# A change to a kernel

A Trainium2 kernel in raw Bass. Each change is traced through the code before it is run; then its result is given, and at the end why.

## The inputs

From the reference program:

~~~python
kernel_name = 'mk_lm_tower_d1_tok_ids512_r4_6e5a39'
~~~

The reference program's inputs, by name, type and shape:

~~~text
x: int32 [2, 1024]
mask_BS_i1_0: int32 [2, 1024]
itok_BS_0_999: int32 [2, 1024]
itok_BS_0_63: int32 [2, 1024]
mask_BS_i0_1: int32 [2, 1024]
mask_BS_b0_1: bool [2, 1024]
L0_tok_emb: float32 [128, 192]
L0_tok_Wq: float32 [2, 192, 192]
L0_tok_bq: float32 [2, 192]
L0_tok_Wk: float32 [2, 192, 192]
L0_tok_bk: float32 [2, 192]
L0_tok_Wv: float32 [2, 192, 192]
L0_tok_bv: float32 [2, 192]
L0_tok_Wo: float32 [2, 192, 192]
L0_tok_bo: float32 [2, 192]
L0_tok_W1: float32 [2, 768, 192]
L0_tok_b1: float32 [2, 768]
L0_tok_W2: float32 [2, 192, 768]
L0_tok_b2: float32 [2, 192]
L0_tok_g1: float32 [2, 192]
L0_tok_beta1: float32 [2, 192]
L0_tok_g2: float32 [2, 192]
L0_tok_beta2: float32 [2, 192]
L0_tok_gf: float32 [192]
L0_tok_betaf: float32 [192]
L0_tok_Wc: float32 [128, 192]
L0_tok_bc: float32 [128]
L0_attn_decay_logit: float32 [128]
L0_attn_W_out: float32 [128, 128]
L0_attn_b_out: float32 [128]
L0_attn_conv_w: float32 [128, 1, 5]
L0_attn_conv_b: float32 [128]
L0_attn_ln1_g: float32 [128]
L0_attn_ln1_b: float32 [128]
L0_attn_ln2_g: float32 [128]
L0_attn_ln2_b: float32 [128]
L0_attn_W1: float32 [256, 128]
L0_attn_b1: float32 [256]
L0_attn_W2: float32 [128, 256]
L0_attn_b2: float32 [128]
L0_ffn_Wg: float32 [128, 8]
L0_ffn_bg: float32 [8]
L0_ffn_W1: float32 [8, 128, 512]
L0_ffn_b1: float32 [8, 512]
L0_ffn_W2: float32 [8, 512, 128]
L0_ffn_b2: float32 [8, 128]
~~~

## The kernel

This version passes the check below. Parts that the changes do not touch are left out, as marked.

~~~python
from contextlib import ExitStack
import numpy as np
import concourse.bass as bass
from concourse import mybir
ALU = mybir.AluOpType
ACT = mybir.ActivationFunctionType
AX = mybir.AxisListType
F32 = mybir.dt.float32
BF16 = mybir.dt.bfloat16
F16 = mybir.dt.float16
I32 = mybir.dt.int32
U8 = mybir.dt.uint8
P = 128
B, T = 2, 1024
NB = T // P
CH = 512
NC = T // CH
BPC = CH // P
L, D, H, FF = 2, 192, 12, 768
DH = D // H
DLO, DHI = P, D - P
DM = 128
HID = 256
KC = 5
E, EH = 8, 512
EPS = 1e-5
# ... lines 27 to 35 left out
K_ALL = 103
VW = 3 * DH + 1
# ... lines 38 to 43 stand in the diff
ROW = U - LEAD
# ... lines 45 to 51 stand in the diff
        work_sems = []
        def sem(name, work=True):
            s = ctx.enter_context(nc.semaphore(name))
            if work:
                work_sems.append(s)
            return s
        ps = [ctx.enter_context(nc.psum_tensor(f"bank{i}", [P, CH], F32)) for i in range(8)]
# ... lines 59 to 79 left out
        idf = sb("idf", [P, P], F32)
# ... lines 81 to 83 left out
        colc = sb("colc", [P, 4], F32)
        bm = sb("bm", [P, D], F32)
        ones = sb("ones", [P, P], F32)
        onesb = sb("onesb", [P, P], BF16)
        epst = sb("epst", [P, 1], F32)
# ... lines 89 to 93 left out
        q0s = sb("q0s", [P, H, H], BF16)
# ... lines 95 to 114 left out
        cst = sb("cst", [P, NB, 6], F32)
        cmv = sb("cmv", [P, 2, NB, 2], F32)
        cve = sb("cve", [P, 2, NB], F32)
        crs = sb("crs", [P, 2, NB], F32)
        zt = sb("zt", [P, 2, D], F32)
# ... lines 120 to 126 left out
        ab1s = sb("ab1s", [P, 2], F32)
        aw2s = sb("aw2s", [P, 2, DM], F32)
# ... lines 129 to 140 stand in the diff
                return layers.enter_context(nc.sbuf_tensor(name, shape, dt))
            stack = lsb("stack", [P, 2 * H, T], BF16)
            nat = lsb("nat", [P, NB, 2 * H, NPIECE], BF16)
            p32 = lsb("p32", [P, RING, 3 * P], F32)
            p1 = lsb("p1", [P, RING, 3 * P], F16)
            p2 = lsb("p2", [P, RING, 3 * P], F16)
# ... lines 147 to 154 stand in the diff
                return retention.enter_context(nc.sbuf_tensor(name, [P, width], F32))[:, :]
            x1 = rsb("x1", T)
            st = rsb("st", T)
# ... lines 158 to 166 stand in the diff
        padw = (ata[0:1, :], atb[0:1, :])
        arrive = sem("arrive", False)
        go = sem("go", False)
# ... lines 170 to 175 stand in the diff
        kb_out = sem("kb_out")
        rows_in = sem("rows_in")
# ... lines 178 to 233 left out
        z_ready = sem("z_ready")
        z_mm = sem("z_mm")
        ln_out = sem("ln_out")
# ... lines 237 to 241 left out
        c_stats = sem("c_stats")
# ... lines 243 to 245 left out
        g_ready = sem("g_ready")
        lg_mm = sem("lg_mm")
# ... lines 248 to 265 stand in the diff
        ROUNDS = 1 + L + 1
        class Link:
            def __init__(self, eng, own):
                self.eng, self.own, self.count = eng, own, 0
            def link(self, ins):
                self.count += 1
                ins.then_inc(self.own, 1)
                self.eng.wait_ge(self.own, self.count)
            def mark(self, ins):
                self.count += 1
                ins.then_inc(self.own, 1)
                return self.count
            def restart(self):
                self.count = 0
# ... lines 280 to 301 left out
        def blk(n, k=1):
            return slice(n * P, (n + k) * P)
# ... lines 304 to 307 left out
        consts = [
            (idf[:, :], ident), (bandf[:, :, :], band), (colc[:, :], cols), (embs[:, :], emb),
            (lfa[:, :], lnf[0:DLO, :]), (lfb[0:DHI, :], lnf[DLO:D, :]),
# ... lines 311 to 317 stand in the diff
        @block.sync
        def _(sp):
            def load_qkv(l):
                w = wqkv[bass.ds(l, 1), :, :].rearrange("o k n -> (o k) n")
                sp.dma_start(wqa[:, :], w[0:DLO, :]).then_inc(wqkv_in, 16)
                sp.dma_start(wqb[0:DHI + 1, :], w[DLO:D + 1, :]).then_inc(wqkv_in, 16)
            def load_rest(l):
# ... lines 325 to 329 left out
                for dst, src in ((woa[:, :], o[0:DLO, :]), (wob[0:DHI + 1, :], o[DLO:D + 1, :]),
# ... lines 331 to 334 left out
                    sp.dma_start(dst, src).then_inc(wrest_in, 16)
            for dst, src in consts[:early]:
                sp.dma_start(dst, src).then_inc(const_in, 16)
            sp.wait_ge(const_in, 16 * len(consts))
            sp.sem_inc(setup, 1)
            sp.wait_ge(setup, 5)
            with sp.Fori(0, B) as b:
                sp.dma_start(idsi, x[bass.ds(b, 1), :].to_broadcast([P, T])).then_inc(ids_in, 16)
                sp.dma_start(padu[:, :], pad[bass.ds(b, 1), :]).then_inc(pad_in, 16)
                load_qkv(0)
                sp.wait_ge(ids_in, 16)
                sp.wait_ge(wqkv_in, 32)
                end_round(sp, b * ROUNDS)
                with sp.Fori(0, L) as l:
                    sp.dma_start(stack[R_BIAS:R_MAX, 0:H, :].rearrange("p h t -> p (h t)"), qrows).then_inc(rows_in, 16)
                    sp.dma_start(stack[R_MAX:K_ALL, H:2 * H, :].rearrange("p h t -> p (h t)"), krows).then_inc(rows_in, 16)
                    for h in range(H):
                        sp.dma_start(stack[R_BIAS:R_MAX, H + h, :], kbrow[0:1, :, :]).then_inc(kb_out, 16)
                    load_rest(l)
                    for n in range(NB):
                        sp.wait_ge(mt_copied, n + 1)
# ... lines 356 to 358 left out
                    sp.wait_ge(m_in[0], 48 * NB // 2)
                    sp.wait_ge(m_in[1], 48 * NB // 2)
                    load_qkv(1 - l)
# ... lines 362 to 382 stand in the diff
                                            pattern=[[1, D]], channel_multiplier=-DH))
            ch.link(nc.gpsimd.affine_select(out=bm[:, :], in_=bm[:, :], compare_op=ALU.is_ge, fill=0.0, base=DH - 1,
# ... lines 385 to 394 left out
            def rstd_of_half(j, w, c):
                cb = slice(c * BPC, (c + 1) * BPC)
                pool.wait_ge(c_stats, j + 1)
# ... lines 398 to 400 left out
            with pool.Fori(0, B) as b:
                end_round(pool, b * ROUNDS, True)
                with pool.Fori(0, L) as l:
# ... lines 404 to 406 left out
                    for s in range(U + 18):
                        u = s - 1
                        if 0 <= u < U and u % SHARE != SHARE - 1:
# ... lines 410 to 413 left out
                            nc.gpsimd.tensor_tensor(p2[:, u % RING, 0:w], p32[:, u % RING, 0:w], p1[:, u % RING, 0:w],
                                                    ALU.subtract).then_inc(p2_pool, 1)
                        n, r = divmod(s, H)
                        for g, at in ((0, 4), (1, 10)):
                            if r == at and n < NB:
# ... lines 419 to 425 left out
                                nc.gpsimd.tensor_tensor(
                                    pvt[:, g, 0, :, :], v0b[:, half(g), :],
                                    eg[:, n % 4, half(g)].unsqueeze(2).to_broadcast([P, HH, DH]),
                                    ALU.mult).then_inc(pvg_ready, 1)
# ... lines 430 to 443 left out
                    rstd_of(j)
                sg.meet()
# ... lines 446 to 453 stand in the diff
            for dst, src in consts[early:]:
                act.dma_start(dst, src).then_inc(const_in, 16)
# ... lines 456 to 462 stand in the diff
                act.wait_ge(z_mm, j + 1)
                bank = ps[4 + j % 2]
                for i, (d, (g, o)) in enumerate(zip(dst, gb)):
                    ins = nc.scalar.activation(d, bank[0:d.shape[0], i * P:(i + 1) * P], ACT.Identity, bias=o, scale=g)
                ins.then_inc(ln_out, 1)
            def norm_out_d(n):
                act.wait_ge(z_mm, NB + n + 1)
                nc.scalar.activation(xn[:, 2 + n * P:2 + (n + 1) * P], ps[4 + n % 2][:, 0:P], ACT.Identity,
                                     bias=l12[:, 1:2], scale=l12[:, 0:1]).then_inc(ln_out, 1)
            with act.Fori(0, B) as b:
# ... lines 473 to 477 left out
                with act.Fori(0, L) as l:
                    sg.restart()
                    for n in range(NB):
                        act.wait_ge(qk_mm, n + 1)
                        nc.scalar.activation(nat[:, n, :, 0:DH],
                                             ps[n % 2][:, 0:2 * D].rearrange("p (h d) -> p h d", d=DH),
                                             ACT.Copy).then_inc(qk_p1, 1)
                        act.wait_ge(v_mm, n + 1)
                        nc.scalar.activation(vst[:, n, :, 0:DH],
                                             ps[2 + n % 2][:, 0:D].rearrange("p (h d) -> p h d", d=DH),
                                             ACT.Copy).then_inc(v_p1, 1)
# ... lines 489 to 491 left out
                        nc.scalar.activation(nat[:, n, H:2 * H, K_ROWS[1][0]:K_ROWS[1][0] + DH], r[:, H:2 * H, :],
                                             ACT.Copy).then_inc(qk_p2, 1)
                        act.wait_ge(v_res, n + 1)
                        nc.scalar.activation(vst[:, n, :, DH:2 * DH],
                                             resv[:, n % 2, :].rearrange("p (h d) -> p h d", d=DH),
                                             ACT.Copy).then_inc(v_p2, 1)
                    for k in range(0, 2 * H, 2):
                        act.wait_ge(tr_mm, k + 1)
                        nc.scalar.activation(stack[0:NPIECE, k, :], psb[4 + k % 4][0:NPIECE, :],
                                             ACT.Copy).then_inc(ev_act, 1)
# ... lines 502 to 542 left out
                    for kind, i in SEQ_C:
# ... lines 544 to 548 left out
                        if kind == "hid":
                            act.wait_ge(h_mm, i + 1)
                            c, m = divmod(i, FF // P)
                            if c:
                                act.wait_ge(y_mm, NB + BPC)
                            nc.scalar.activation(hid[:, m, :], ps[6 + i % 2][:, :], ACT.Relu).then_inc(h_relu, 1)
# ... lines 555 to 560 left out
                nc.scalar.activation(dcol[:, 1:2], dcol[:, 0:1], ACT.Exp, scale=-1.0).then_inc(act_own, 1)
                sg.meet()
                for c in range(NC):
                    act.wait_ge(h_sums, c + 1)
                    nc.scalar.activation(h0[:, c * CH:(c + 1) * CH], ps[c][:, :], ACT.Copy).then_inc(h0_kept, 1)
# ... lines 566 to 568 left out
                for n in range(NB):
                    act.wait_ge(z_mm, 2 * NB + n + 1)
                    nc.scalar.activation(ht[:, blk(n)], ps[4 + n % 2][:, 0:P], ACT.Identity, bias=l12[:, 3:4],
                                         scale=l12[:, 2:3]).then_inc(ln_out, 1)
                sg.meet()
                for i in range(NC * 2):
                    c, m = divmod(i, 2)
                    act.wait_ge(g_mm, i + 1)
                    nc.scalar.activation(gl[:, m * T + c * CH:m * T + (c + 1) * CH], ps[6 + i % 2][:, :], ACT.Gelu,
                                         bias=ab1s[:, m:m + 1]).then_inc(g_ready, 1)
                for n in range(NB):
# ... lines 580 to 601 stand in the diff
            sg = Stages(dve)
            dve.wait_ge(const_in, 16 * len(consts))
            for k in range(KC):
                nc.vector.tensor_scalar(diag[:, k, :], idf[:, :], cw[:, k:k + 1], None, ALU.mult)
            dve.drain().then_inc(setup, 1)
            dve.wait_ge(setup, 5)
            def stats(j, src, wait=True):
                if wait:
                    dve.wait_ge(y_mm, j + 1)
                ch.link(nc.vector.bn_stats(stt_[:, j % 4, :], src))
                nc.vector.bn_aggr(mv[:, j % 4, :], stt_[:, j % 4, :]).then_inc(y_stats, 1)
            def normed(j, src, dst):
# ... lines 614 to 621 stand in the diff
                ch.restart()
                dve.wait_ge(ids_in, 16)
                nc.vector.tensor_scalar(oneh, idsi, colc[:, 0:1], None, ALU.is_equal).then_inc(onehot_ready, 1)
# ... lines 625 to 632 left out
                with dve.Fori(0, L) as l:
# ... lines 634 to 636 left out
                    nc.vector.tensor_scalar(wqb[0:DHI + 1, 0:D], wqb[0:DHI + 1, 0:D], 0.25, None,
                                            ALU.mult).then_inc(glob_ready, 1)
                    for n in range(NB):
# ... lines 640 to 642 left out
                        nc.vector.tensor_tensor(r, heads(ps[n % 2][:, 0:2 * D]), nat[:, n, :, 0:DH],
                                                ALU.subtract).then_inc(qk_res, 1)
                        dve.wait_ge(v_p1, n + 1)
                        nc.vector.tensor_tensor(rv, heads(ps[2 + n % 2][:, 0:D]), vst[:, n, :, 0:DH],
                                                ALU.subtract).then_inc(v_res, 1)
# ... lines 648 to 651 left out
                        for t, rows, rr in ((q, Q_ROWS, r[:, 0:H, :]), (k, K_ROWS, r[:, H:2 * H, :])):
                            a, c, d = rows[1][0], rows[1][1], rows[2][0]
                            nc.vector.tensor_copy(t[:, :, c:c + DH], t[:, :, a:a + DH])
                            ins = nc.vector.tensor_tensor(t[:, :, d:d + DH], rr, t[:, :, a:a + DH], ALU.subtract)
# ... lines 656 to 668 left out
                    for s in range(-LEAD, U + 18):
                        v, u = s + LEAD, s - 1
                        if s == -LEAD + 2:
                            dve.wait_ge(v0_mm, 1)
                            for g in range(2):
# ... lines 674 to 677 left out
                                ins = nc.vector.tensor_tensor(v0b[:, half(g), :], pv[:, :, 0:DH], v0t[:, 1, half(g), :],
# ... lines 679 to 695 left out
                        if s == U + 4:
                            dve.wait_ge(og_mm, 1)
                            for g in range(2):
                                v_ = ps[1 - g][0:H, 0:HH * VW].rearrange("p (h w) -> p h w", w=VW)
                                for i in range(3):
                                    ins = nc.vector.tensor_tensor(
# ... lines 702 to 792 left out
                def half_stats(w, c, src):
                    for n in range(c * BPC, (c + 1) * BPC):
                        ins = nc.vector.bn_stats(cst[:, n, :], src[:, blk(n)])
                    ch.link(ins)
                    for n in range(c * BPC, (c + 1) * BPC):
                        ins = nc.vector.bn_aggr(cmv[:, w, n, :], cst[:, n, :])
                    ins.then_inc(c_stats, 1)
                def c_normed(w, n, src, dst):
                    return nc.vector.tensor_scalar(dst, src[:, blk(n)], cmv[:, w, n, 0:1], crs[:, w, n:n + 1],
                                                   ALU.subtract, ALU.mult)
# ... lines 803 to 811 left out
                for n in range(NB):
                    dve.wait_ge(c_rstd, NC + n // BPC + 1)
                    if n >= 2:
                        dve.wait_ge(z_mm, NB + n - 1)
                    c_normed(1, n, x1, zt[:, n % 2, 0:DM]).then_inc(z_ready, 1)
                sg.meet()
                ch.link(nc.vector.tensor_scalar(d1, xn[:, 2:2 + T], dcol[:, 2:3], None, ALU.mult))
                nc.vector.tensor_tensor_scan(st, dcol[:, 3:4].to_broadcast([P, T]), d1, 0.0, ALU.mult,
                                             ALU.add).then_inc(s_ready, 1)
                for k in range(NB + 1):
# ... lines 822 to 825 left out
                    if k >= 1:
                        n = k - 1
                        if n >= 2:
                            dve.wait_ge(z_mm, 2 * NB + n - 1)
                        normed(NB + n, x1[:, blk(n)], zt[:, n % 2, 0:DM]).then_inc(z_ready, 1)
                sg.meet()
                for c in range(NC):
# ... lines 833 to 845 stand in the diff
                ch.link(nc.vector.tensor_reduce(gs[:, 0, :], gt[:, 0, :, :], AX.X, ALU.max))
                top = gs[:, 0, :].unsqueeze(2).to_broadcast([P, NB, E])
                nc.vector.tensor_tensor(gt[:, 1, :, :], gt[:, 0, :, :], top, ALU.subtract).then_inc(lg_sub, 1)
                ch.link(nc.vector.tensor_tensor(gt[:, 3, :, :], gt[:, 0, :, :], top, ALU.is_equal))
                for e in range(E):
                    ins = nc.vector.tensor_scalar(gt[:, 4, :, e], gt[:, 3, :, e], float(E - e), None, ALU.mult)
                ch.link(ins)
# ... lines 853 to 888 stand in the diff
            mm = nc.tensor.matmul
            pe.wait_ge(const_in, 16 * len(consts))
            pe.drain().then_inc(setup, 1)
            pe.wait_ge(setup, 5)
            def ln_transpose(j, zc, width):
                pe.wait_ge(z_ready, zc + 1)
                if zc >= 2:
                    pe.wait_ge(ln_out, zc - 1)
                bank = ps[4 + zc % 2]
                ins = nc.tensor.transpose(bank[:, 0:P], zt[:, zc % 2, 0:P], idf[:, :])
                if width > P:
                    ins = nc.tensor.transpose(bank[0:width - P, P:2 * P], zt[:, zc % 2, P:width], idf[:, :])
                ins.then_inc(z_mm, 1)
            with pe.Fori(0, B) as b:
# ... lines 903 to 908 left out
                with pe.Fori(0, L) as l:
# ... lines 910 to 1046 left out
                    for kind, i in SEQ_C:
# ... lines 1048 to 1068 left out
                        if kind == "hid":
# ... lines 1070 to 1073 left out
                            cs = slice(c * CH, (c + 1) * CH)
# ... lines 1075 to 1104 left out
                for n in range(NB + 2):
                    if n < NB:
                        y = ps[n % 4][:, 0:DM]
                        if n >= 4:
                            pe.wait_ge(z_ready, 2 * NB + n - 3)
                            convolve(n)
                        mm(y, st[:, blk(n)], wos[:, :], start=False, stop=False)
                        mm(y, ones[0:2, :], bo2s[:, :], start=False, stop=True).then_inc(y_mm, 1)
# ... lines 1113 to 1121 left out
                for n in range(NB):
# ... lines 1123 to 1125 left out
                    y = ps[c][:, blk(n % BPC)]
                    for m in range(2):
                        mm(y, gl[:, m * T + n * P:m * T + (n + 1) * P], aw2s[:, m, :], start=m == 0, stop=False)
                    ins = mm(y, ones[0:1, :], ab2s[:, :], start=False, stop=True)
# ... lines 1130 to 1178 stand in the diff
        seq.append(("y", i))
        if i >= 1:
# ... lines 1181 to 1201 left out
def kernel(**inputs):
# ... lines 1203 to 1213 left out
        return _np.concatenate([w, r], axis=1)
    def row(v):
        return v.reshape(1, -1)
    def columns(*vs):
        return _np.stack(vs, axis=-1)
    p, q = _np.arange(P)[:, None], _np.arange(P)[None, :]
    low = _np.where(q < p, BAND_OUT, 0.0).astype(_np.float32)
    high = _np.where(q > p, BAND_OUT, 0.0).astype(_np.float32)
    cols = _np.zeros((P, 4), _np.float32)
    cols[:, 0] = _np.arange(P)
    cols[0:NPIECE, 1] = 1.0
# ... lines 1225 to 1230 stand in the diff
        "w2": _np.transpose(g[t + "W2"], (0, 2, 1)),
        "rw": _np.stack([_np.concatenate([eye, g[t + "b2"][l][None, :]]) for l in range(L)]),
# ... lines 1233 to 1235 left out
        "ident": _np.eye(P, dtype=_np.float32), "band": _np.stack([low, high], axis=1), "cols": cols,
        "decay": g[a + "decay_logit"].reshape(-1, 1), "convw": g[a + "conv_w"].reshape(DM, KC),
        "wout": g[a + "W_out"].T, "bo2": _np.stack([g[a + "b_out"], g[a + "conv_b"]]),
        "ln12": columns(*(g[a + n] for n in ("ln1_g", "ln1_b", "ln2_g", "ln2_b"))),
# ... lines 1240 to 1247 stand in the diff
    nc = _bacc.Bacc("TRN2", target_bir_lowering=False, num_devices=1)
    held, args = {}, []
    for name, v in arrays.items():
        v = _np.ascontiguousarray(v)
# ... lines 1252 to 1258 left out
~~~

## The check

Each version is built for the chip and then run in the instruction-level simulator with its race detector on. The run must end, and the outputs must be finite and agree with the reference within bounds. A version can fail by a data race, a semaphore race, a deadlock, NaN or inf, wrong values, a read of memory that it has not written, or a refusal by the build. The simulator fills memory that was never written with NaN and refuses most reads of bytes that still belong to an earlier tile. The race detector takes semaphore waits and drains, with what follows from them, as order. Queue order serves between TensorE's matmuls and transposes, except in the row-tile case below; on another engine it does not order a compute instruction's write after an earlier compute instruction's read, whatever the distance. It also counts as data races, when nothing orders them, two engines on one PSUM bank and 32-partition quadrant, reads included; two matmuls from different row tiles of one tiling mode into one bank and quadrant; and two Pool instructions in which different Q7 cores both read or both write the same 16 partitions, the cores being counted from each operand's start partition. A wait on an engine's compute instruction covers its earlier compute instructions. Most reads of SBUF or PSUM bytes last written under another tensor's name are refused, padding included.

## Change 1, to the kernel above

~~~diff
--- before.py
+++ after.py
@@ -38,6 +38,19 @@
 HH = H // 2
 LEAD = 24
 PV_LAG = 4
+NT = (B * T + E * (P - 1)) // P
+REGION = B * T
+ROWS = E * REGION + NT * P
+RW = 2 * DM + 2
+NO_TOKEN = float(1 << 30)
+XBUF, OBUF = 4, 4
+RT_BEFORE, RT_BASE = 0, P
+RT_AGAIN = RT_BASE + E
+RT_STARTS = RT_AGAIN + E * NB
+RT_TILE = RT_STARTS + B * NB
+RT_E = RT_TILE + NT
+RT_TOKEN = RT_E + E
+RT_WIDTH = RT_TOKEN + NB
 SHARE = 6
 RING = 6
 U = NB * H
@@ -45,7 +58,7 @@
 def window(n):
     return [m for m in (n - 1, n, n + 1) if 0 <= m < NB]
 def program(nc, x, pad, emb, wqkv, wo, w1, w2, rw, lnl, lnf, wc, ident, band, cols, decay, convw, wout, bo2,
-            ln12, aw1, ab1, aw2, ab2, wg, bg, mw1, mb1, mw2, mb2, qrows, krows, out):
+            ln12, aw1, ab1, aw2, ab2, wg, bg, mw1, mb1, mw2, mb2, route, qrows, krows, out):
     with ExitStack() as ctx:
         def sb(name, shape, dt):
             return ctx.enter_context(nc.sbuf_tensor(name, shape, dt))
@@ -129,12 +142,20 @@
         ab2s = sb("ab2s", [1, DM], F32)
         wgs = sb("wgs", [P, E], F32)
         bgs = sb("bgs", [1, E], F32)
-        mb1s = sb("mb1s", [P, E, EH // P], F32)
-        mb2s = sb("mb2s", [P, E], F32)
-        rowe = sb("rowe", [E, E, P], BF16)
+        rts = sb("rts", [P, RT_WIDTH], F32)
+        before = rts[:, RT_BEFORE:RT_BEFORE + P]
+        base_of = rts[:, RT_BASE:RT_BASE + E]
+        again = rts[:, RT_AGAIN:RT_AGAIN + E * NB]
+        starts = rts[:, RT_STARTS:RT_STARTS + B * NB]
+        tile_no = rts[:, RT_TILE:RT_TILE + NT]
+        e_no = rts[:, RT_E:RT_E + E]
+        token = rts[:, RT_TOKEN:RT_TOKEN + NB]
         gt = sb("gt", [P, 6, NB, E], F32)
         gs = sb("gs", [P, 4, NB], F32)
-        selt = sb("selt", [E, T], BF16)
+        seen = sb("seen", [P, E], F32)
+        rk = sb("rk", [P, 4, E * NB], F32)
+        slotf = sb("slotf", [P, NB], F32)
+        slot = sb("slot", [P, NB], I32)
         xn = sb("xn", [P, T + KC - 1], F32)
         with ExitStack() as layers:
             def lsb(name, shape, dt):
@@ -147,8 +168,7 @@
             hid = lsb("hid", [P, FF // P, CH], F32)
         h0 = sb("h0", [P, T], F32)
         xm = sb("xm", [P, T], F32)
-        acc = sb("acc", [P, T], F32)
-        mw1s = sb("mw1s", [P, E, EH], F32)
+        trow = sb("trow", [P, NB, RW], F32)
         mw2s = sb("mw2s", [P, E, EH // P, DM], F32)
         with ExitStack() as retention:
             def rsb(name, width):
@@ -158,9 +178,20 @@
             d1 = rsb("d1", T)
             gl = rsb("gl", 2 * T)
             ht = rsb("ht", T)
-        ehs = sb("ehs", [P, 2, EH // P, CH], F32)
-        ey = sb("ey", [P, 2, CH], F32)
-        mask = sb("mask", [P, 2, CH], BF16)
+        xt = sb("xt", [P, XBUF, RW], F32)
+        w1t = sb("w1t", [P, XBUF, EH], F32)
+        b1t = sb("b1t", [P, XBUF, EH // P], F32)
+        b2t = sb("b2t", [P, XBUF, DM], F32)
+        xtt = sb("xtt", [P, 2, P], F32)
+        eht = sb("eht", [P, 2, EH // P, P], F32)
+        yt = sb("yt", [P, 2, DM], F32)
+        ot = sb("ot", [P, OBUF, DM], F32)
+        tiles = sb("tiles", [P, 4, E], F32)
+        tmp = sb("tmp", [P, NT * E], F32)
+        tof = sb("tof", [P, 4, NT], F32)
+        toi = sb("toi", [P, 3, NT], I32)
+        dest = sb("dest", [P, NT], I32)
+        xs = nc.dram_tensor("xs", [ROWS, RW], F32, kind="Internal").ap()
         idsi = hid[:, 0:2, :].rearrange("p a b -> p (a b)").bitcast(I32)
         oneh = hid[:, 2:4, :].rearrange("p a b -> p (a b)")
         pfull = hid[0:H, 0:4, :].rearrange("p (i a) b -> p i (a b)", i=2)
@@ -170,6 +201,18 @@
         spare = sem("spare", False)
         const_in = sem("const_in", False)
         setup = sem("setup", False)
+        scattered = sem("scattered", False)
+        table_ready = sem("table_ready", False)
+        moe_own = sem("moe_own", False)
+        xt_in = [sem(f"xt_in{i}", False) for i in range(XBUF)]
+        xt_mm = sem("xt_mm", False)
+        xt_copied = sem("xt_copied", False)
+        e_mm = sem("e_mm", False)
+        e_relu = sem("e_relu", False)
+        ey_mm = sem("ey_mm", False)
+        o_ready = sem("o_ready", False)
+        dest_ready = sem("dest_ready", False)
+        o_out = [sem(f"o_out{i}", False) for i in range(OBUF)]
         stage = sem("stage")
         ids_in = sem("ids_in")
         pad_in = sem("pad_in")
@@ -248,18 +291,8 @@
         lg_sub = sem("lg_sub")
         lg_exp = sem("lg_exp")
         sel_ready = sem("sel_ready")
-        st_mm = sem("st_mm")
-        st_copied = sem("st_copied")
-        ey_masked = sem("ey_masked")
-        mask_mm = sem("mask_mm")
-        mask_copied = sem("mask_copied")
-        o_mm = sem("o_mm")
-        e_mm = sem("e_mm")
-        e_relu = sem("e_relu")
-        ey_mm = sem("ey_mm")
-        acc_done = sem("acc_done")
-        o_ready = sem("o_ready")
-        o_out = sem("o_out")
+        rank_mm = sem("rank_mm")
+        slot_ready = sem("slot_ready")
         mw_in = sem("mw_in")
         first, last = min(s.num for s in work_sems), max(s.num for s in work_sems)
         assert last - first + 1 == len(work_sems)
@@ -311,7 +344,7 @@
             (wca[:, :], wc[0:DLO, :]), (wcb[0:DHI + 1, :], wc[DLO:D + 1, :]),
             (dcol[:, 0:1], decay), (cw[:, :], convw), (wos[:, :], wout), (bo2s[:, :], bo2),
             (l12[:, :], ln12), (aw1s[:, :], aw1), (ab1s[:, :], ab1), (aw2s[:, :, :], aw2), (ab2s[:, :], ab2),
-            (wgs[:, :], wg), (bgs[:, :], bg), (mb1s[:, :, :], mb1), (mb2s[:, :], mb2),
+            (wgs[:, :], wg), (bgs[:, :], bg), (rts[:, :], route),
         ]
         early = 10
         block = ctx.enter_context(nc.Block())
@@ -362,21 +395,32 @@
                     sp.wait_ge(wqkv_in, 32)
                     sp.wait_ge(wrest_in, 128)
                     end_round(sp, b * ROUNDS + 1 + l)
-                sp.dma_start(mw1s[:, :, :], mw1).then_inc(mw_in, 16)
                 sp.dma_start(mw2s[:, :, :, :], mw2).then_inc(mw_in, 16)
-                for n in range(NB):
-                    sp.wait_ge(o_ready, n + 1)
-                    sp.dma_start(out[bass.ds(b, 1), blk(n), :].rearrange("o p m -> (o p) m"),
-                                 h0[:, blk(n)]).then_inc(o_out, 16)
-                sp.wait_ge(o_out, 16 * NB)
-                sp.wait_ge(mw_in, 32)
+                sp.wait_ge(mw_in, 16)
                 end_round(sp, b * ROUNDS + 1 + L)
+            sp.wait_ge(scattered, 16 * B * NB)
+            sp.wait_ge(table_ready, 1)
+            for i in range(NT):
+                e = sp.value_load(toi[0:1, 0, i:i + 1], min_val=0, max_val=E - 1)
+                row = sp.value_load(toi[0:1, 1, i:i + 1], min_val=0, max_val=ROWS - P)
+                if i >= XBUF:
+                    sp.wait_ge(xt_mm, i - XBUF + 1)
+                    sp.wait_ge(e_relu, i - XBUF + 1)
+                    sp.wait_ge(o_ready, i - XBUF + 1)
+                    sp.wait_ge(dest_ready, i - XBUF + 1)
+                sp.dma_start(xt[:, i % XBUF, :], xs[bass.ds(row, P), :]).then_inc(xt_in[i % XBUF], 16)
+                sp.dma_start(w1t[:, i % XBUF, :],
+                             mw1[bass.ds(e, 1), :, :].rearrange("o k n -> (o k) n")).then_inc(xt_in[i % XBUF], 16)
+                sp.dma_start(b1t[:, i % XBUF, :],
+                             mb1[bass.ds(e, 1), :, :].rearrange("o k n -> (o k) n")).then_inc(xt_in[i % XBUF], 16)
+                sp.dma_start(b2t[:, i % XBUF, :],
+                             mb2[bass.ds(e, 1), :].to_broadcast([P, DM])).then_inc(xt_in[i % XBUF], 16)
         @block.gpsimd
         def _(pool):
             ch = Link(pool, pool_own)
             sg = Stages(pool)
             for t, value in ((xb[DHI:DHI + 1, :], 1.0), (atb[DHI:DHI + 1, :], 1.0), (ones[:, :], 1.0), (onesb[:, :], 1.0),
-                             (q0s[:, :, :], 0.0), (epst[:, :], EPS), (xn[:, :], 0.0), (bm[:, :], 1.0),
+                             (q0s[:, :, :], 0.0), (epst[:, :], EPS), (xn[:, :], 0.0), (bm[:, :], 1.0), (seen[:, :], 0.0),
                              (vst[:, :, :, 3 * DH:VW], 1.0)):
                 ch.link(nc.gpsimd.memset(t, value))
             ch.link(nc.gpsimd.affine_select(out=bm[:, :], in_=bm[:, :], compare_op=ALU.is_ge, fill=0.0, base=0,
@@ -446,8 +490,22 @@
                 for c in range(NC):
                     rstd_of_half(2 * NC + c, 0, c)
                 sg.meet()
+                pool.wait_ge(slot_ready, 1)
+                for n in range(NB):
+                    nc.gpsimd.indirect_dma_start(
+                        out=xs[:, :], out_offset=bass.IndirectOffsetOnAxis(ap=slot[:, n:n + 1], axis=0),
+                        in_=trow[:, n, :], in_offset=None).then_inc(scattered, 16)
                 sg.meet()
                 end_round(pool, b * ROUNDS + 1 + L, True)
+            flat = out.rearrange("b t m -> (b t) m")
+            for i in range(NT):
+                pool.wait_ge(dest_ready, i + 1)
+                pool.wait_ge(o_ready, i + 1)
+                nc.gpsimd.indirect_dma_start(
+                    out=flat, out_offset=bass.IndirectOffsetOnAxis(ap=dest[:, i:i + 1], axis=0),
+                    in_=ot[:, i % OBUF, :], in_offset=None, bounds_check=B * T - 1, oob_is_err=False).then_inc(o_out[i % OBUF], 16)
+            for i in range(OBUF):
+                pool.wait_ge(o_out[i], 16 * ((NT - 1 - i) // OBUF + 1))
         @block.scalar
         def _(act):
             sg = Stages(act)
@@ -456,7 +514,6 @@
             act.wait_ge(const_in, 16 * len(consts))
             nc.scalar.activation(idb[:, :], idf[:, :], ACT.Copy)
             nc.scalar.activation(bandb[:, :, :], bandf[:, :, :], ACT.Copy)
-            nc.scalar.activation(rowe[:, :, :], idf[0:E, 0:E].unsqueeze(2).to_broadcast([E, E, P]), ACT.Copy)
             act.drain().then_inc(setup, 1)
             act.wait_ge(setup, 5)
             def norm_out(j, k, dst, gb):
@@ -580,22 +637,18 @@
                     act.wait_ge(z_mm, 3 * NB + n + 1)
                     nc.scalar.activation(xm[:, blk(n)], ps[4 + n % 2][:, 0:P], ACT.Copy).then_inc(ln_out, 1)
                 sg.meet()
-                for k in range(E * NC):
-                    if k == 1:
-                        act.wait_ge(lg_sub, 1)
-                        nc.scalar.activation(gt[:, 2, :, :], gt[:, 1, :, :], ACT.Exp).then_inc(lg_exp, 1)
-                        act.wait_ge(st_mm, 1)
-                        nc.scalar.activation(selt[:, 0:CH], ps[2][0:E, :], ACT.Copy)
-                        nc.scalar.activation(selt[:, CH:T], ps[3][0:E, :], ACT.Copy).then_inc(st_copied, 1)
-                    if k >= 2:
-                        act.wait_ge(ey_mm, k - 1)
-                    for m in range(EH // P):
-                        i = k * (EH // P) + m
-                        act.wait_ge(e_mm, i + 1)
-                        nc.scalar.activation(ehs[:, k % 2, m, :], ps[4 + i % 4][:, :], ACT.Relu,
-                                             bias=mb1s[:, k // NC, m:m + 1]).then_inc(e_relu, 1)
+                act.wait_ge(lg_sub, 1)
+                nc.scalar.activation(gt[:, 2, :, :], gt[:, 1, :, :], ACT.Exp).then_inc(lg_exp, 1)
                 sg.meet()
                 end_round(act, b * ROUNDS + 1 + L)
+            for i in range(NT):
+                act.wait_ge(e_mm, i + 1)
+                if i >= 2:
+                    act.wait_ge(ey_mm, i - 1)
+                for m in range(EH // P):
+                    ins = nc.scalar.activation(eht[:, i % 2, m, :], ps[2 + i % 2][:, blk(m)], ACT.Relu,
+                                               bias=b1t[:, i % XBUF, m:m + 1])
+                ins.then_inc(e_relu, 1)
         @block.vector
         def _(dve):
             ch = Link(dve, dve_own)
@@ -614,8 +667,6 @@
                 dve.wait_ge(y_rstd, j + 1)
                 return nc.vector.tensor_scalar(dst, src, mv[:, j % 4, 0:1], rstd[:, j % 4:j % 4 + 1],
                                                ALU.subtract, ALU.mult)
-            def chunk(t, j):
-                return t[:, (j % NC) * CH:(j % NC + 1) * CH]
             def heads(t):
                 return t.rearrange("p (h d) -> p h d", d=DH)
             with dve.Fori(0, B) as b:
@@ -833,13 +884,19 @@
                     cs = slice(c * CH, (c + 1) * CH)
                     dve.wait_ge(mlp_mm, c + 1)
                     ch.link(nc.vector.tensor_tensor(x1[:, cs], ps[c][:, :], x1[:, cs], ALU.add))
-                    ch.link(nc.vector.tensor_tensor(h0[:, cs], h0[:, cs], x1[:, cs], ALU.add))
-                    half_stats(0, c, h0)
+                    ch.link(nc.vector.tensor_tensor(trow[:, c * BPC:(c + 1) * BPC, DM:2 * DM],
+                                                    h0[:, cs].rearrange("p (n m) -> p n m", m=DM),
+                                                    x1[:, cs].rearrange("p (n m) -> p n m", m=DM), ALU.add))
+                    for n in range(c * BPC, (c + 1) * BPC):
+                        ins = nc.vector.bn_stats(cst[:, n, :], trow[:, n, DM:2 * DM])
+                    ch.link(ins)
+                    for n in range(c * BPC, (c + 1) * BPC):
+                        ins = nc.vector.bn_aggr(cmv[:, 0, n, :], cst[:, n, :])
+                    ins.then_inc(c_stats, 1)
                 for n in range(NB):
                     dve.wait_ge(c_rstd, 2 * NC + n // BPC + 1)
-                    if n >= 2:
-                        dve.wait_ge(z_mm, 3 * NB + n - 1)
-                    c_normed(0, n, h0, zt[:, n % 2, 0:DM]).then_inc(z_ready, 1)
+                    nc.vector.tensor_scalar(trow[:, n, 0:DM], trow[:, n, DM:2 * DM], cmv[:, 0, n, 0:1], crs[:, 0, n:n + 1],
+                                            ALU.subtract, ALU.mult).then_inc(z_ready, 1)
                 sg.meet()
                 dve.wait_ge(lg_mm, 1)
                 ch.link(nc.vector.tensor_copy(gt[:, 0, :, :], ps[0][:, 0:NB * E].rearrange("p (n e) -> p n e", e=E)))
@@ -853,36 +910,75 @@
                 ch.link(nc.vector.tensor_reduce(gs[:, 1, :], gt[:, 4, :, :], AX.X, ALU.max))
                 nc.vector.tensor_tensor(gt[:, 5, :, :], gt[:, 4, :, :],
                                         gs[:, 1, :].unsqueeze(2).to_broadcast([P, NB, E]), ALU.is_equal).then_inc(sel_ready, 1)
-                for k in range(E * NC + 2):
-                    if k >= 2 + NC:
-                        j = k - 2
-                        dve.wait_ge(ey_masked, j + 1)
-                        if j >= 2 * NC:
-                            dve.wait_ge(acc_done, j - 2 * NC + 1)
-                        nc.vector.tensor_tensor(chunk(acc, j), ey[:, j % 2, :], chunk(acc, j), ALU.add).then_inc(acc_done, 1)
-                    if k == 0:
-                        dve.wait_ge(lg_exp, 1)
-                        ch.link(nc.vector.tensor_reduce(gs[:, 2, :], gt[:, 2, :, :], AX.X, ALU.add))
-                        ch.link(nc.vector.reciprocal(gs[:, 3, :], gs[:, 2, :]))
-                    if 1 <= k <= E * NC:
-                        j = k - 1
-                        dve.wait_ge(mask_mm, j + 1)
-                        if j >= 2:
-                            dve.wait_ge(ey_masked, j - 1)
-                        if j >= 2 + NC:
-                            dve.wait_ge(acc_done, j - 2 - NC + 1)
-                        nc.vector.tensor_copy(mask[:, j % 2, :], ps[2 + j % 2][:, :]).then_inc(mask_copied, 1)
-                        dve.wait_ge(mask_copied, j + 1)
-                        dve.wait_ge(ey_mm, j + 1)
-                        nc.vector.scalar_tensor_tensor(ey[:, j % 2, :] if j >= NC else chunk(acc, j), ps[j % 2][:, :],
-                                                       mb2s[:, j // NC:j // NC + 1], mask[:, j % 2, :],
-                                                       ALU.add, ALU.mult).then_inc(ey_masked, 1)
-                for n in range(NB):
-                    dve.wait_ge(o_mm, n // BPC + 1)
-                    nc.vector.scalar_tensor_tensor(h0[:, blk(n)], ps[4 + n // BPC][:, blk(n % BPC)], gs[:, 3, n:n + 1],
-                                                   h0[:, blk(n)], ALU.mult, ALU.add).then_inc(o_ready, 1)
+                by_e = "p (e n) -> p e n"
+                nc.vector.tensor_copy(trow[:, :, 2 * DM + 1].bitcast(I32), token)
+                dve.wait_ge(lg_exp, 1)
+                ch.link(nc.vector.tensor_reduce(gs[:, 2, :], gt[:, 2, :, :], AX.X, ALU.add))
+                nc.vector.reciprocal(trow[:, :, 2 * DM], gs[:, 2, :])
+                dve.wait_ge(rank_mm, 1)
+                inside = ps[1][:, 0:NB * E].rearrange("p (n e) -> p e n", e=E)
+                counts = ps[1][:, NB * E:2 * NB * E].rearrange("p (n e) -> p e n", e=E)
+                cnt, cum, at = (rk[:, i, :].rearrange(by_e, n=NB) for i in range(3))
+                ch.link(nc.vector.tensor_copy(cnt, counts))
+                ch.link(nc.vector.tensor_tensor(rk[:, 3, 0:E], cnt[:, :, 0], seen[:, :], ALU.add))
+                ch.link(nc.vector.tensor_tensor(at, inside, cnt, ALU.subtract))
+                ch.link(nc.vector.tensor_copy(cnt[:, :, 0], rk[:, 3, 0:E]))
+                ch.link(nc.vector.tensor_tensor_scan(rk[:, 1, :], again, rk[:, 0, :], 0.0, ALU.mult, ALU.add))
+                ch.link(nc.vector.tensor_tensor(at, at, cum, ALU.add))
+                ch.link(nc.vector.tensor_tensor(at, at, base_of.unsqueeze(2).to_broadcast([P, E, NB]), ALU.add))
+                ch.link(nc.vector.tensor_tensor(at, at, gt[:, 5, :, :].rearrange("p n e -> p e n"), ALU.mult))
+                ch.link(nc.vector.tensor_reduce(slotf[:, :], rk[:, 2, :].rearrange("p (e n) -> p n e", n=NB), AX.X, ALU.add))
+                nc.vector.tensor_copy(seen[:, :], cum[:, :, NB - 1])
+                nc.vector.tensor_scalar(token, token, float(T), None, ALU.add)
+                nc.vector.tensor_copy(slot[:, :], slotf[:, :]).then_inc(slot_ready, 1)
                 sg.meet()
                 end_round(dve, b * ROUNDS + 1 + L)
+            mo = Link(dve, moe_own)
+            over = tmp[:, 0:E * B * NB].rearrange("p (e k) -> p e k", e=E)
+            mo.link(nc.vector.tensor_tensor(over, seen[:, :].unsqueeze(2).to_broadcast([P, E, B * NB]),
+                                            starts.unsqueeze(1).to_broadcast([P, E, B * NB]), ALU.is_gt))
+            mo.link(nc.vector.tensor_reduce(tiles[:, 0, :], over, AX.X, ALU.add))
+            mo.link(nc.vector.memset(tiles[:, 3, :], 1.0))
+            mo.link(nc.vector.tensor_tensor_scan(tiles[:, 1, :], tiles[:, 3, :], tiles[:, 0, :], 0.0, ALU.mult, ALU.add))
+            mo.link(nc.vector.tensor_tensor(tiles[:, 2, :], tiles[:, 1, :], tiles[:, 0, :], ALU.subtract))
+            by_tile = tmp[:, :].rearrange("p (i e) -> p i e", e=E)
+            def each_tile(t):
+                return t.unsqueeze(2).to_broadcast([P, NT, E])
+            def each_e(t):
+                return t.unsqueeze(1).to_broadcast([P, NT, E])
+            mo.link(nc.vector.tensor_tensor(by_tile, each_tile(tile_no), each_e(tiles[:, 1, :]), ALU.is_ge))
+            mo.link(nc.vector.tensor_reduce(tof[:, 0, :], by_tile, AX.X, ALU.add))
+            mo.link(nc.vector.tensor_scalar(tof[:, 0, :], tof[:, 0, :], float(E - 1), None, ALU.min))
+            mo.link(nc.vector.tensor_copy(toi[:, 0, :], tof[:, 0, :]))
+            mo.link(nc.vector.tensor_tensor(by_tile, each_tile(tof[:, 0, :]), each_e(e_no), ALU.is_equal))
+            mo.link(nc.vector.tensor_tensor(by_tile, by_tile, each_e(tiles[:, 2, :]), ALU.mult))
+            mo.link(nc.vector.tensor_reduce(tof[:, 1, :], by_tile, AX.X, ALU.add))
+            mo.link(nc.vector.tensor_tensor(tof[:, 1, :], tile_no, tof[:, 1, :], ALU.subtract))
+            mo.link(nc.vector.tensor_scalar(tof[:, 1, :], tof[:, 1, :], float(P), None, ALU.mult))
+            mo.link(nc.vector.scalar_tensor_tensor(tof[:, 2, :], tof[:, 0, :], float(REGION), tof[:, 1, :], ALU.mult, ALU.add))
+            nc.vector.tensor_copy(toi[:, 1, :], tof[:, 2, :]).then_inc(table_ready, 1)
+            mo.link(nc.vector.tensor_tensor(by_tile, each_tile(tof[:, 0, :]), each_e(e_no), ALU.is_equal))
+            mo.link(nc.vector.tensor_tensor(by_tile, by_tile, each_e(seen[:, :]), ALU.mult))
+            mo.link(nc.vector.tensor_reduce(tof[:, 3, :], by_tile, AX.X, ALU.add))
+            mo.link(nc.vector.tensor_tensor(tof[:, 3, :], tof[:, 3, :], tof[:, 1, :], ALU.subtract))
+            mo.link(nc.vector.tensor_scalar(tof[:, 3, :], tof[:, 3, :], colc[:, 0:1], NO_TOKEN, ALU.is_le, ALU.mult))
+            mo.link(nc.vector.tensor_copy(toi[:, 2, :], tof[:, 3, :]))
+            for i in range(NT + 1):
+                if i < NT:
+                    dve.wait_ge(xt_mm, i + 1)
+                    if i >= 2:
+                        dve.wait_ge(e_mm, i - 1)
+                    nc.vector.tensor_copy(xtt[:, i % 2, :], ps[i % 2][:, 0:P]).then_inc(xt_copied, 1)
+                    nc.vector.tensor_tensor(dest[:, i:i + 1], xt[:, i % XBUF, RW - 1:RW].bitcast(I32), toi[:, 2, i:i + 1],
+                                            ALU.bitwise_or).then_inc(dest_ready, 1)
+                if i >= 1:
+                    k = i - 1
+                    dve.wait_ge(ey_mm, k + 1)
+                    mo.link(nc.vector.tensor_tensor(yt[:, k % 2, :], ps[4 + k % 2][:, 0:DM], b2t[:, k % XBUF, :], ALU.add))
+                    if k >= OBUF:
+                        dve.wait_ge(o_out[k % OBUF], 16 * (k // OBUF))
+                    nc.vector.scalar_tensor_tensor(ot[:, k % OBUF, :], yt[:, k % 2, :], xt[:, k % XBUF, 2 * DM:2 * DM + 1],
+                                                   xt[:, k % XBUF, DM:2 * DM], ALU.mult, ALU.add).then_inc(o_ready, 1)
         @block.tensor
         def _(pe):
             sg = Stages(pe)
@@ -1130,49 +1226,46 @@
                     if n % BPC == BPC - 1:
                         ins.then_inc(mlp_mm, 1)
                 for n in range(NB):
-                    ln_transpose(0, 3 * NB + n, DM)
+                    pe.wait_ge(z_ready, 3 * NB + n + 1)
+                    if n >= 2:
+                        pe.wait_ge(ln_out, 3 * NB + n - 1)
+                    nc.tensor.transpose(ps[4 + n % 2][:, 0:P], trow[:, n, 0:DM], idf[:, :]).then_inc(z_mm, 1)
                 sg.meet()
                 for n in range(NB):
                     mm(ps[0][:, n * E:(n + 1) * E], xm[:, blk(n)], wgs[:, :], start=True, stop=False)
                     ins = mm(ps[0][:, n * E:(n + 1) * E], ones[0:1, :], bgs[:, :], start=False, stop=True)
                 ins.then_inc(lg_mm, 1)
-                pe.wait_ge(mw_in, 32)
-                for k in range(E * NC + 1):
-                    if k < E * NC:
-                        e, c = divmod(k, NC)
-                        for m in range(EH // P):
-                            i = k * (EH // P) + m
-                            if i >= 4:
-                                pe.wait_ge(e_relu, i - 3)
-                            mm(ps[4 + i % 4][:, :], mw1s[:, e, m * P:(m + 1) * P], xm[:, c * CH:(c + 1) * CH], start=True,
-                               stop=True).then_inc(e_mm, 1)
-                    if k == 0:
-                        pe.wait_ge(sel_ready, 1)
-                        for n in range(NB):
-                            ins = nc.tensor.transpose(ps[2 + n // BPC][0:E, blk(n % BPC)], gt[:, 5, n, :], idf[:, :])
-                        ins.then_inc(st_mm, 1)
-                    if k >= 1:
-                        j = k - 1
-                        e, c = divmod(j, NC)
-                        if j == 0:
-                            pe.wait_ge(st_copied, 1)
-                        if j >= 2:
-                            pe.wait_ge(ey_masked, j - 1)
-                            pe.wait_ge(mask_copied, j - 1)
-                        mm(ps[2 + j % 2][:, :], rowe[:, e, :], selt[:, c * CH:(c + 1) * CH], start=True,
-                           stop=True).then_inc(mask_mm, 1)
-                        for m in range(EH // P):
-                            pe.wait_ge(e_relu, j * (EH // P) + m + 1)
-                            ins = mm(ps[j % 2][:, :], mw2s[:, e, m, :], ehs[:, j % 2, m, :], start=m == 0,
-                                     stop=m == EH // P - 1)
-                        ins.then_inc(ey_mm, 1)
-                for c in range(NC):
-                    pe.wait_ge(acc_done, NC * (E - 2) + 1 + c)
-                    for n in range(BPC):
-                        ins = nc.tensor.transpose(ps[4 + c][:, blk(n)], acc[:, blk(c * BPC + n)], idf[:, :])
-                    ins.then_inc(o_mm, 1)
+                pe.wait_ge(sel_ready, 1)
+                sel = gt[:, 5, :, :].rearrange("p n e -> p (n e)")
+                mm(ps[1][:, 0:NB * E], before, sel, start=True, stop=True)
+                mm(ps[1][:, NB * E:2 * NB * E], ones[:, :], sel, start=True, stop=True).then_inc(rank_mm, 1)
                 sg.meet()
                 end_round(pe, b * ROUNDS + 1 + L)
+            pe.wait_ge(table_ready, 1)
+            for i in range(NT + 2):
+                if i < NT:
+                    pe.wait_ge(xt_in[i % XBUF], 64 * (i // XBUF + 1))
+                    if i >= 2:
+                        pe.wait_ge(xt_copied, i - 1)
+                    nc.tensor.transpose(ps[i % 2][:, 0:P], xt[:, i % XBUF, 0:DM], idf[:, :]).then_inc(xt_mm, 1)
+                if 1 <= i <= NT:
+                    k = i - 1
+                    pe.wait_ge(xt_copied, k + 1)
+                    if k >= 2:
+                        pe.wait_ge(e_relu, k - 1)
+                    for m in range(EH // P):
+                        ins = mm(ps[2 + k % 2][:, blk(m)], w1t[:, k % XBUF, blk(m)], xtt[:, k % 2, :], start=True, stop=True)
+                    ins.then_inc(e_mm, 1)
+                if i >= 2:
+                    k = i - 2
+                    e = pe.value_load(toi[0:1, 0, k:k + 1], min_val=0, max_val=E - 1)
+                    pe.wait_ge(e_relu, k + 1)
+                    if k >= 2:
+                        pe.wait_ge(o_ready, k - 1)
+                    for m in range(EH // P):
+                        ins = mm(ps[4 + k % 2][:, 0:DM], eht[:, k % 2, m, :],
+                                 mw2s[:, bass.ds(e, 1), m, :].rearrange("p o m -> p (o m)"), start=m == 0, stop=m == EH // P - 1)
+                    ins.then_inc(ey_mm, 1)
 def _seq_c():
     seq = []
     def y(i):
@@ -1225,6 +1318,14 @@
     cols[R_FULL:R_MAX, 2] = 1.0
     cols[:, 3] = -0.5
     eye = _np.eye(D, dtype=_np.float32)
+    route = _np.zeros((P, RT_WIDTH), _np.float32)
+    route[:, RT_BEFORE:RT_BEFORE + P] = p < q
+    route[:, RT_BASE:RT_BASE + E] = REGION * _np.arange(E)
+    route[:, RT_AGAIN:RT_AGAIN + E * NB] = _np.arange(E * NB) % NB != 0
+    route[:, RT_STARTS:RT_STARTS + B * NB] = P * _np.arange(B * NB)
+    route[:, RT_TILE:RT_TILE + NT] = _np.arange(NT)
+    route[:, RT_E:RT_E + E] = _np.arange(E)
+    route[:, RT_TOKEN:RT_TOKEN + NB] = P * _np.arange(NB)[None, :] + _np.arange(P)[:, None]
     arrays = {
         "x": g["x"], "pad": g["mask_BS_b0_1"].view(_np.int32), "emb": g[t + "emb"],
         "wqkv": cat(["Wq", "Wk", "Wv"], ["bq", "bk", "bv"]), "wo": cat(["Wo"], ["bo"]), "w1": cat(["W1"], ["b1"]),
@@ -1240,8 +1341,8 @@
         "aw1": g[a + "W1"].T, "ab1": g[a + "b1"].reshape(2, P).T,
         "aw2": g[a + "W2"].T.reshape(2, P, DM).transpose(1, 0, 2), "ab2": row(g[a + "b2"]),
         "wg": g[f + "Wg"], "bg": row(g[f + "bg"]),
-        "mw1": g[f + "W1"].transpose(1, 0, 2), "mb1": g[f + "b1"].reshape(E, EH // P, P).transpose(2, 0, 1),
-        "mw2": g[f + "W2"].reshape(E, EH // P, P, DM).transpose(2, 0, 1, 3), "mb2": g[f + "b2"].T,
+        "mw1": g[f + "W1"], "mb1": g[f + "b1"].reshape(E, EH // P, P).transpose(0, 2, 1),
+        "mw2": g[f + "W2"].reshape(E, EH // P, P, DM).transpose(2, 0, 1, 3), "mb2": g[f + "b2"], "route": route,
         "qrows": _np.repeat([[1], [1], [0], [0]], H * T, axis=1).astype(_mybir.dt.np(_mybir.dt.bfloat16)),
         "krows": _np.ones((3, H * T), _mybir.dt.np(_mybir.dt.bfloat16)),
     }
~~~

### Trace

1. The diff, in order.
- Constants: NT = (2048 + 8·127)//128 = 23, REGION = 2048, ROWS = 16384 + 2944 = 19328, RW = 258. RT offsets are 0, 128, 136, 200, 216, 239, 247, so RT_WIDTH is 255.
- Buffers: out go `mb1s`, `mb2s`, `rowe`, `selt`, `acc`, `mw1s`, `ehs`, `ey`, `mask`. In come `rts`, `seen`, `rk`, `slotf`, `slot`, `trow`, `xt`, `w1t`, `b1t`, `b2t`, `xtt`, `eht`, `yt`, `ot`, the tables, and DRAM `xs`.
- Semaphores: `scattered`, `table_ready`, `moe_own` and the tile semaphores are created with `work=False`. `rank_mm` and `slot_ready` are work semaphores.
- SP: loads `mw2s` once per batch, then runs 23 tile loads after the batch loop.
- Pool: memset of `seen`, 8 scatters per batch, 23 output scatters.
- ACT: one `gt` Exp per batch, and Relu in the tail.
- DVE: `trow` rows, ranks, slots, tables, and the tail.
- PE: transposes from `trow`, rank matmuls into bank 1, tail banks 0 to 5.
- Host: `route` and new layouts for `mw1`, `mb1`, `mb2`.

2. Space. `mw1s` and `ehs` alone release 16 KiB each. The larger additions are `trow` 8256 B, `w1t` 8192 B, `xt` 4128 B, `eht` 4096 B, and `b2t` and `ot` 2048 B each. The total shrinks.

3. Who writes the new constants? `rts` comes from `consts`, whose wait uses `len(consts)`. That list loses two entries and gains one, and every waiter uses the length. `seen` is zeroed by Pool before setup. Both are written under their own names.

4. Ranks, batch 0. `before` has 1 where p < q, so `lhsT.T @ rhs` counts earlier tokens in the block. The ones matmul gives counts per block. Bank 1 columns 0:64 and 64:128 are disjoint and each is a single matmul, so the second start does not spoil the first. `at = inside - cnt`, then `+ cum`, gives the prefix before block n plus the inside rank. For n = 0, `cnt` gets `seen` added only after `at` was formed, so the result is inside + seen. `again` restarts the scan at each expert. The slots are correct, and each link orders its dependent operation.

5. Tail tiles. `starts` is 0, 128, ..., 1920, and `seen > start` yields ceil(count/128). The tile number compared with the cumulative count gives e, capped at 7. The row is e·2048 + 128·local. The largest row possible, with local at most 22, is 14336 + 2816 = 17152, within 19328 − 128 = 19200. No index leaves the bounds.

6. Tail slots. Does `xt` slot 0 get overwritten at i = 4 too early? SP waits `xt_mm`, `e_relu`, `o_ready` and `dest_ready` at 1, which cover the transpose, first-layer weights and bias, residual with `b2t`, and token reads. Each slot semaphore gets 64 per use, and PE waits 64·(i//4+1). At i = 22 that is 384, the sixth load of slot 2. Closed.

7. Banks in the tail. PE tile i into banks 0/1 waits `xt_copied >= i-1`; banks 2/3 wait `e_relu >= k-1`; banks 4/5 wait `o_ready >= k-1`. `xtt` waits `e_mm >= i-1`, and `eht` waits `ey_mm >= i-1`. `yt` at k overwrites what the operation of k−2 read, and the `mo.link` wait at k−1 falls after that reader is issued only for its own write at k−1. That write follows the reader in DVE order, and a wait on it covers earlier ones. `ot` waits `o_out` at 16·(k//4), and the last Pool waits are 96, 96, 96 and 80 for slots 0 to 3. Closed.

8. Progress. At PE trip i, transpose i needs tile i−2 copied. The first layer of tile i−1 needs its copy, which DVE makes before it waits for `ey_mm` of tile i−2. PE then issues that second layer. No cycle appears.

9. `pe.wait_ge(mw_in, 32)` is gone. PE reads `mw2s` only in the tail, after `xt_in`. SP issues those loads after its own `sp.wait_ge(mw_in, 16)` of both batches. Ordered.

10. What did the removed SP block carry? It held `sp.wait_ge(o_out, 16 * NB)` before `end_round`, so a batch ended only after its output DMAs completed. The replacement in the loop is Pool's `indirect_dma_start(... in_=trow[:, n, :] ...).then_inc(scattered, 16)`. Does anything wait for it before the round ends? The semaphore is new, so all its uses are in the diff: the increment, and `sp.wait_ge(scattered, 16 * B * NB)`, which stands after the batch loop.

11. Batch 1 by hand. Batch 0 issues eight scatters (16·8 = 128 on completion) that read `trow` and `slot`. Pool then passes `sg.meet()` and `end_round`. Those helpers' bodies are left out, but nothing in the diff makes them wait on `scattered`. The Trainium skill's page on DMA says that the completion semaphore at its full increment is what shows that the data has landed; passing the issue point does not. In batch 1, DVE writes `trow[:, c * BPC:(c + 1) * BPC, DM:2 * DM]` after `mlp_mm`, and later `slot[:, :]`. Neither has an explicit wait on `scattered` before it. The time between is long, yet no printed edge orders the DMA's read before the DVE write. The first wait on 256 can only come after batch 1's own scatters. This is likely an unordered write after read on `trow`, and also on `slot`.

12. Unwritten rows. Eight expert counts are seldom all multiples of 128, and 23 tiles exceed what 2048 tokens fill unless there are many partial tiles. `xs` is Internal and is never filled, so `xt` takes unwritten rows. `dest` ORs 2^30 in, and the bounds check drops those rows from the output. Still, the never-written contents go through the DMA, the transpose and the matmuls, where NaN or an unwritten read could be reported. This comes after the batch loop, later than step 11.

13. Weighing. Indices, ranks, tail slots and banks close. Two exposures remain: the reuse of `trow` and `slot` in batch 1 with no printed completion wait, which likely exists on every schedule and is met first, and the unwritten `xs` rows in the tail. The forecast is a data race between the batch 0 scatter's read and batch 1's DVE write, with the unwritten rows as the second candidate.

Verdict before the run: it fails with a data race (chance of passing: 17 in 100).

### Result

The version produced NaN or inf.

~~~text
NonfiniteError: xs has 2580 nan elements, 7.8125%
~~~

## Trying a fix

Step 12 found it: 2580 is 10·258, ten rows of `RW` elements, and 7.8125% of one `[P, RW]` read from `xs` (33024 elements). The tail load meets never-scattered rows; every row needs finite contents before the scatters.

~~~diff
--- before.py
+++ after.py
@@ -203,4 +203,5 @@
         setup = sem("setup", False)
         scattered = sem("scattered", False)
+        cleared = sem("cleared", False)
         table_ready = sem("table_ready", False)
         moe_own = sem("moe_own", False)
@@ -372,4 +373,9 @@
             sp.sem_inc(setup, 1)
             sp.wait_ge(setup, 5)
+            xs_rows = xs.rearrange("(p k) r -> p (k r)", p=P)
+            for k in range(0, ROWS // P, 3):
+                w = min(3, ROWS // P - k) * RW
+                sp.dma_start(xs_rows[:, k * RW:k * RW + w], xn[:, 0:w]).then_inc(cleared, 16)
+            sp.wait_ge(cleared, 16 * ((ROWS // P + 2) // 3))
             with sp.Fori(0, B) as b:
                 sp.dma_start(idsi, x[bass.ds(b, 1), :].to_broadcast([P, T])).then_inc(ids_in, 16)
~~~

Fifty-one DMAs copy Pool's zeroed `xn` over all 151 rows per partition of `xs`. SP waits for 816 before it loads the ids, so the scatters and the later writes of `xn` follow. Padding rows become zeros, and their output index stays out of bounds. One semaphore is added. The reuse of `trow` and `slot` from step 11 is untouched and may now be reported; that is the main risk. Chance of passing: 66 in 100.

The patched version passed the check.

The pass confirms that filling `xs` ends the report. It does not settle step 11's reuse of `trow` and `slot`; the patched version was not run on a chip. "every row needs finite contents" is too wide: by step 5 no tile reads past row 17279. The patch cures the fault and keeps the routing. That the fill reads `xn` after Pool's memset, and that the scatters come after the ids load, rests partly on left-out lines, Pool's increment of `setup` among them.

## Why change 1 failed

The rule is the check's: never-written memory is NaN, and a NaN met on the way can fail the run, whatever is masked afterwards. Before the change there was no internal buffer to leave short: each expert multiplied whole chunks of `xm`, which ACT had copied for all tokens, and unselected tokens were masked in data that had been written.

On a chip the rows would hold whatever HBM held. Garbage token bits ORed with 2^30 may not all be dropped, and whether an fp32 transpose spreads a NaN is left open here. Harm is unclear, not run.

The trace in hindsight. The forecast was wrong. Step 12 reached the cause, then step 13 ranked it second and chose the race as present "on every schedule". Step 12 left the consequence at "could be reported", although the check states that unwritten memory is NaN. It also let the bounds check stand as full protection for the output, without asking what the sign bit of a garbage token word does.

Step 11's race was not reported. The patched version keeps the same scatters, the same `trow` and `slot` writes and no earlier wait on `scattered`, and it passed with the detector on, so the certainty was not earned. Whether an edge orders them rests on left-out lines, the bodies of `sg.meet()` and `end_round` among them. No printed line shows what orders them; that pass does not settle the chip. Step 5 checked that rows stay within bounds, but not that anyone had written them.

To carry over. When a change routes rows through an internal DRAM buffer and reads it back in fixed 128-row tiles, compare the rows written with the rows read for a partial tile and for surplus tiles. Masking the result afterwards does not make the read defined.
